# First version of a three-layer CIN kernel in raw Bass: five engine programs, split fp32r matmuls and hand-counted semaphores

A Trainium2 kernel in raw Bass, reviewed for correctness before it was run.

## The reference

~~~python
import numpy as np
import jax
import jax.numpy as jnp
def _softmax(x, axis=-1):
    return jax.nn.softmax(x, axis=axis)
def _gelu(x):
    return jax.nn.gelu(x, approximate=True)
def _silu(x):
    return jax.nn.silu(x)
def _sigmoid(x):
    return jax.nn.sigmoid(x)
def _layernorm(x, axis=-1, eps=1e-5):
    m = jnp.mean(x, axis=axis, keepdims=True)
    v = jnp.var(x, axis=axis, keepdims=True)
    return (x - m) / jnp.sqrt(v + eps)
def _scatter_add(tgt, idx, src, axis=0):
    return tgt.at[idx].add(src)
def _segment_sum(src, seg, n):
    return jax.ops.segment_sum(src, seg, n)
kernel_name = 'mk_rec_standalone_d1_rec_c916c6'
def setup_inputs(seed: int = 0):
    np.random.seed(seed)
    _w = jnp.asarray
    def _rec_inputs():
        import jax
        import jax.numpy as jnp
        _rk = jax.random.key(seed)
        r_embedded_features = -0.000611745 + 1.00059 * jax.random.normal(jax.random.fold_in(_rk, 1), (1024, 39, 16), jnp.float32)
        return r_embedded_features
    r_embedded_features = _rec_inputs()
    def _L0_rec_setup():
        import jax, jax.numpy as jnp
        import numpy as np
        B, F0, D = (4096, 39, 16)
        CIN = [128, 128, 128]
        def _cin_layer(X0, Xi, W, b):
            H = W.shape[0]
            F0_, Fi = (X0.shape[1], Xi.shape[1])
            Wr = W.reshape(H, F0_, Fi)
            return jnp.einsum('hjk,bjd,bkd->bhd', Wr, X0, Xi) + b[None, :, None]
        key = jax.random.key(seed)
        ks = jax.random.split(key, 4)
        x = jax.random.normal(ks[0], (B, F0, D), dtype=jnp.float32)
        fields = [F0] + CIN
        inp = {'embedded_features': x}
        for i in range(len(CIN)):
            cin = F0 * fields[i]
            cout = fields[i + 1]
            kw = jax.random.fold_in(ks[1], i)
            inp[f'W{i}'] = jax.random.normal(kw, (cout, cin), dtype=jnp.float32) / np.sqrt(cin)
            inp[f'b{i}'] = jnp.zeros((cout,), dtype=jnp.float32)
        return inp
    _L0_rec_all = _L0_rec_setup()
    _L0_rec_in = {k: v for k, v in _L0_rec_all.items() if k in ('W0', 'b0', 'W1', 'b1', 'W2', 'b2', )}
    del _L0_rec_all
    return {
        "r_embedded_features": r_embedded_features,
        "L0_rec_W0": _L0_rec_in["W0"],
        "L0_rec_b0": _L0_rec_in["b0"],
        "L0_rec_W1": _L0_rec_in["W1"],
        "L0_rec_b1": _L0_rec_in["b1"],
        "L0_rec_W2": _L0_rec_in["W2"],
        "L0_rec_b2": _L0_rec_in["b2"],
    }
def reference(r_embedded_features, L0_rec_W0, L0_rec_b0, L0_rec_W1, L0_rec_b1, L0_rec_W2, L0_rec_b2):
    import jax
    import jax.numpy as jnp
    def _L0_rec_ref(embedded_features, W0, b0, W1, b1, W2, b2):
        import jax, jax.numpy as jnp
        import numpy as np
        B, F0, D = (4096, 39, 16)
        CIN = [128, 128, 128]
        def _cin_layer(X0, Xi, W, b):
            H = W.shape[0]
            F0_, Fi = (X0.shape[1], Xi.shape[1])
            Wr = W.reshape(H, F0_, Fi)
            return jnp.einsum('hjk,bjd,bkd->bhd', Wr, X0, Xi) + b[None, :, None]
        X0 = embedded_features
        Ws = [(W0, b0), (W1, b1), (W2, b2)]
        Xi = X0
        res = []
        for W, b in Ws:
            Xi = _cin_layer(X0, Xi, W, b)
            res.append(Xi.sum(axis=2))
        return jnp.concatenate(res, axis=1)
    y = _L0_rec_ref(r_embedded_features, L0_rec_W0, L0_rec_b0, L0_rec_W1, L0_rec_b1, L0_rec_W2, L0_rec_b2)
    return y
_drawn_inputs = setup_inputs
def setup_inputs(seed=0):
    import zlib
    import numpy as np
    out = dict(_drawn_inputs(seed))
    spreads = {'L0_rec_b0': (0.0, 0.1), 'L0_rec_b1': (0.0, 0.1), 'L0_rec_b2': (0.0, 0.1)}
    factors = {}
    for name, (base, spread) in spreads.items():
        noise = np.random.default_rng([zlib.crc32(name.encode()), seed]).standard_normal(out[name].shape)
        drawn = base * np.exp(spread * noise) if base else spread * noise
        out[name] = jnp.asarray(drawn.astype(out[name].dtype))
    for name, factor in factors.items():
        out[name] = (out[name] * factor).astype(out[name].dtype)
    return out
~~~

## The kernel

A first version; none has passed the check yet.

The kernel computes the three Compressed Interaction Network layers for 1024 samples, in 32 macros of 512 (sample, embedding) columns, two macros per loop trip. Layer 0 uses the symmetry of the field products: 20 cyclic shifts packed three to a matmul, spread by a 0/1 matmul whose fp32r operand carries a high and a low part. Layer 1 runs three fp32r matmuls per chunk of four fields, and ScalarE, VectorE and GpSimd weigh and sum the results. Layer 2 first reduces over the embedding axis through a masked `diag` matmul, then contracts with W2 once per step, while layer 0 of the next macro is interleaved with layer 1 of the current one.

~~~python
from contextlib import ExitStack
import concourse.bass as bass
import numpy as np
from concourse import mybir
P = 128
BATCH, FIELDS, EMB = 1024, 39, 16
HID = 128
COLS = BATCH * EMB
TILE_B = P // EMB
MACRO = 512
TILES = MACRO // P
MACROS = COLS // MACRO
STEPS = MACROS // 2
STEP_B = 2 * TILES * TILE_B
COPIES = P // FIELDS
SHIFTS = (FIELDS + 1) // 2
GROUPS = -(-SHIFTS // COPIES)
LOW = 64
CJ = 4
CHUNKS = -(-FIELDS // CJ)
JX = FIELDS + 1
ACT_CHUNKS = (1, 3, 6, 8)
DVE_CHUNKS = tuple(c for c in range(CHUNKS) if c not in ACT_CHUNKS)
NA, ND = len(ACT_CHUNKS), len(DVE_CHUNKS)
MC = TILES * CHUNKS
BANKS = 4
SEL_AT = [3 + 9 * g // 2 for g in range(GROUPS)]
SUM_AT = [s + 4 for s in SEL_AT]
T_AT = 6
SAVE_AT = 8
R_AT = 3
F32 = mybir.dt.float32
F32R = mybir.dt.float32r
ALU = mybir.AluOpType
ACT = mybir.ActivationFunctionType
AX_X = mybir.AxisListType.X
def first_at(chunks, at):
    return min(t * CHUNKS + c for t in range(TILES) for c in chunks if t * CHUNKS + c >= at)
def cin_kernel(nc, x_sel, x_rep, x_row, spread, own, w0a, w0b, w1, w2, b0, b1, b2, out):
    with ExitStack() as ctx:
        def sb(name, shape, dt=F32):
            return ctx.enter_context(nc.sbuf_tensor(name, shape, dt))
        def psum(name, shape):
            return ctx.enter_context(nc.psum_tensor(name, shape, F32))
        def sem(name):
            return ctx.enter_context(nc.semaphore(name))
        y = [psum(f"y{b}", [P, CJ, HID]) for b in range(BANKS)]
        spread_ps = psum("spread_ps", [P, MACRO])
        x1_ps = psum("x1_ps", [P, MACRO])
        pair_ps = psum("pair_ps", [P, JX, TILE_B])
        r_ps = psum("r_ps", [P, STEP_B])
        w0_a = sb("w0_a", [P, GROUPS, HID])
        w0_b = sb("w0_b", [P, GROUPS, HID])
        w0_s = sb("w0_s", [P, GROUPS, HID])
        w1_f = sb("w1_f", [P, FIELDS, HID])
        w1_h = sb("w1_h", [P, FIELDS, HID], F32R)
        w1_l = sb("w1_l", [P, FIELDS, HID], F32R)
        w2_s = sb("w2_s", [P, FIELDS, HID])
        spread_f = sb("spread_f", [P, GROUPS, P])
        spread_r = sb("spread_r", [P, GROUPS, P], F32R)
        own_s = sb("own_s", [P, TILE_B])
        b0_s = sb("b0_s", [P, 1])
        b0_16 = sb("b0_16", [P, 1])
        b1_row = sb("b1_row", [P, HID])
        b2_s = sb("b2_s", [P, 1])
        b2_16 = sb("b2_16", [P, 1])
        xs_f = [sb(f"xs_f{p}", [P, MACRO]) for p in range(2)]
        xs_r = [sb(f"xs_r{p}", [P, MACRO], F32R) for p in range(2)]
        xs_l = sb("xs_l", [P, MACRO])
        xr = [sb(f"xr{p}", [P, MACRO]) for p in range(2)]
        xn = [sb(f"xn{p}", [P, TILES, JX]) for p in range(2)]
        z = [sb(f"z{p}", [P, MACRO]) for p in range(2)]
        x1_h = [sb(f"x1_h{p}", [P, MACRO], F32R) for p in range(2)]
        x1_l = [sb(f"x1_l{p}", [P, MACRO], F32R) for p in range(2)]
        acc_d = [sb(f"acc_d{p}", [P, CJ, HID]) for p in range(2)]
        acc_a = [sb(f"acc_a{p}", [P, CJ, HID]) for p in range(2)]
        prod = [sb(f"prod{p}", [P, CJ, HID]) for p in range(NA - 1)]
        x2 = [sb(f"x2_{p}", [P, HID]) for p in range(2)]
        diag = [sb(f"diag{p}", [P, JX, TILE_B]) for p in range(2)]
        pair = sb("pair", [P, JX, STEP_B])
        out0 = sb("out0", [P, BATCH + MACRO // EMB])
        out1 = sb("out1", [P, STEP_B + BATCH])
        out2 = sb("out2", [P, STEP_B + BATCH])
        s_consts = sem("s_consts")
        s_w1 = [sem(f"s_w1_{q}") for q in range(CHUNKS)]
        s_w2 = sem("s_w2")
        s_x = [sem(f"s_x{p}") for p in range(2)]
        s_xn = [sem(f"s_xn{p}") for p in range(2)]
        s_spread = sem("s_spread")
        s_w0 = sem("s_w0")
        s_w1h = sem("s_w1h")
        s_w1l = sem("s_w1l")
        s_b16 = sem("s_b16")
        s_zero = sem("s_zero")
        s_xhi = sem("s_xhi")
        s_xlo = sem("s_xlo")
        s_xs = sem("s_xs")
        s_sel = sem("s_sel")
        s_z = sem("s_z")
        s_sum0 = sem("s_sum0")
        s_x1h = sem("s_x1h")
        s_x1l = sem("s_x1l")
        s_out0 = sem("s_out0")
        s_y = [sem(f"s_y{b}") for b in range(BANKS)]
        s_dve = sem("s_dve")
        s_act = sem("s_act")
        s_chain = sem("s_chain")
        s_x2 = sem("s_x2")
        s_diag = sem("s_diag")
        s_pair = sem("s_pair")
        s_pair_sb = sem("s_pair_sb")
        s_r = sem("s_r")
        s_out1 = sem("s_out1")
        s_out2 = sem("s_out2")
        s_last = sem("s_last")
        s_store = sem("s_store")
        block = ctx.enter_context(nc.Block())
        CHAIN = NA + 1
        def dve_through(tile, c):
            return ND * (tile + 1) + DVE_CHUNKS.index(c) + 1
        def act_through(tile, c):
            return NA * (tile + 1) + ACT_CHUNKS.index(c) + 1
        @block.sync
        def _(sp):
            def load_x(g, par):
                sp.dma_start(xs_f[par][:, :], x_sel[:, bass.ds(g * MACRO, MACRO)]).then_inc(s_x[par], 16)
                sp.dma_start(xr[par][:, :], x_rep[:, bass.ds(g * MACRO, MACRO)]).then_inc(s_x[par], 16)
            def load_xn(g, par):
                sp.dma_start(xn[par][:, :, :].rearrange("p t j -> p (t j)"),
                             x_row[bass.ds(g * P, P), :]).then_inc(s_xn[par], 16)
            load_x(0, 0)
            for dst, src in ((spread_f[:, :, :], spread), (w0_a[:, :, :], w0a), (w0_b[:, :, :], w0b)):
                sp.dma_start(dst.rearrange("p g m -> p (g m)"), src).then_inc(s_consts, 16)
            sp.dma_start(own_s[:, :], own).then_inc(s_consts, 16)
            sp.dma_start(b0_s[:, :], b0.rearrange("(h o) -> h o", o=1)).then_inc(s_consts, 16)
            sp.dma_start(b2_s[:, :], b2.rearrange("(h o) -> h o", o=1)).then_inc(s_consts, 16)
            sp.dma_start(b1_row[:, :], b1.rearrange("(o h) -> o h", o=1).to_broadcast([P, HID])).then_inc(s_consts, 16)
            load_xn(0, 0)
            w1_v = w1.rearrange("k (j h) -> k j h", h=HID)
            for q in range(CHUNKS):
                js = slice(CJ * q, min(CJ * q + CJ, FIELDS))
                sp.dma_start(w1_f[:, js, :], w1_v[:, js, :]).then_inc(s_w1[q], 16)
            sp.dma_start(w2_s[:, :, :].rearrange("p j h -> p (j h)"), w2).then_inc(s_w2, 16)
            with sp.Fori(0, STEPS) as i:
                for a in range(2):
                    g, par = 2 * i + a + 1, (a + 1) % 2
                    sp.wait_ge(s_sum0, g - 1)
                    load_x(g, par)
                    sp.wait_ge(s_dve, TILES * ND * (g - 1) + ND)
                    sp.wait_ge(s_act, TILES * NA * (g - 1) + NA)
                    sp.wait_ge(s_diag, TILES * (g - 1) + 1)
                    load_xn(g, par)
            sp.wait_ge(s_last, 1)
            sp.dma_start(out[0], out0[:, 0:BATCH]).then_inc(s_store, 16)
            sp.wait_ge(s_out1, STEPS + 1)
            sp.dma_start(out[1], out1[:, STEP_B:]).then_inc(s_store, 16)
            sp.wait_ge(s_out2, STEPS + 1)
            sp.dma_start(out[2], out2[:, STEP_B:]).then_inc(s_store, 16)
            sp.wait_ge(s_store, 48)
        @block.tensor
        def _(pe):
            def spread_fields(g, par, t):
                if t == 0:
                    pe.wait_ge(s_xs, g + 1)
                pe.matmul(spread_ps[:, :], spread_r[:, t, :], xs_r[par][:, :],
                          start=True, stop=True).then_inc(s_sel, 1)
            def sum_products(g, par, t):
                pe.wait_ge(s_z, GROUPS * g + t + 1)
                if t == 0:
                    pe.wait_ge(s_out0, g)
                last = pe.matmul(x1_ps[:, :], w0_s[:, t, :], z[t % 2][:, :],
                                 start=(t == 0), stop=(t == GROUPS - 1))
                if t == GROUPS - 1:
                    last.then_inc(s_sum0, 1)
            def layer1(i, a, t, c):
                q = (a * TILES + t) * CHUNKS + c
                bank = q % BANKS
                tile, before = 2 * TILES * i + (q - BANKS) // CHUNKS, (q - BANKS) % CHUNKS
                if before in ACT_CHUNKS:
                    pe.wait_ge(s_act, act_through(tile, before))
                else:
                    pe.wait_ge(s_dve, dve_through(tile, before))
                js = slice(CJ * c, min(CJ * c + CJ, FIELDS))
                n = js.stop - js.start
                hi = x1_h[a][:, t * P:t * P + P]
                lo = x1_l[a][:, t * P:t * P + P]
                pe.matmul(y[bank][:, 0:n, :], hi, w1_h[:, js, :], start=True, stop=False)
                pe.matmul(y[bank][:, 0:n, :], hi, w1_l[:, js, :], start=False, stop=False)
                pe.matmul(y[bank][:, 0:n, :], lo, w1_h[:, js, :], start=False, stop=True).then_inc(s_y[bank], 1)
            def pair_sums(tile, par):
                pe.wait_ge(s_x2, tile + 2)
                pe.wait_ge(s_diag, tile + 2)
                pe.wait_ge(s_pair_sb, tile + 1)
                pe.matmul(pair_ps[:, :, :], x2[par][:, :], diag[par][:, :, :],
                          start=True, stop=True).then_inc(s_pair, 1)
            def layer2(i):
                pe.wait_ge(s_pair_sb, 2 * TILES * i + 1)
                pe.wait_ge(s_out2, i)
                for j in range(FIELDS):
                    last = pe.matmul(r_ps[:, :], w2_s[:, j, :], pair[:, j, :],
                                     start=(j == 0), stop=(j == FIELDS - 1))
                last.then_inc(s_r, 1)
            pe.wait_ge(s_spread, 1)
            pe.wait_ge(s_w0, 1)
            for t in range(GROUPS):
                spread_fields(0, 0, t)
                sum_products(0, 0, t)
            pe.wait_ge(s_w1h, CHUNKS)
            pe.wait_ge(s_w1l, CHUNKS)
            pe.wait_ge(s_w2, 16)
            pe.wait_ge(s_zero, 1)
            with pe.Fori(0, STEPS) as i:
                for a in range(2):
                    g = 2 * i + a + 1
                    pe.wait_ge(s_x1l, g)
                    for t in range(TILES):
                        for c in range(CHUNKS):
                            r = t * CHUNKS + c
                            if r in SUM_AT:
                                sum_products(g, 1 - a, SUM_AT.index(r))
                            if r in SEL_AT:
                                spread_fields(g, 1 - a, SEL_AT.index(r))
                            if c == T_AT:
                                u = a * TILES + t
                                pair_sums(2 * TILES * i + u - 1, (u + 1) % 2)
                            if (a, t, c) == (0, 1, R_AT):
                                layer2(i)
                            layer1(i, a, t, c)
            pair_sums(TILES * MACROS - 1, 1)
            layer2(STEPS)
        @block.scalar
        def _(act):
            def round_x(g, par, loads):
                act.wait_ge(s_x[par], loads)
                if not isinstance(g, int):
                    act.wait_ge(s_sum0, g - 1)
                act.activation(xs_r[par][:, :], xs_f[par][:, :], ACT.Copy).then_inc(s_xhi, 1)
            def place_low(g, par):
                act.wait_ge(s_xlo, g + 1)
                act.activation(xs_r[par][LOW:, :], xs_l[LOW:, :], ACT.Copy).then_inc(s_xs, 1)
            def round_x1(g, par):
                act.wait_ge(s_sum0, g + 1)
                act.activation(x1_h[par][:, :], x1_ps[:, :], ACT.Identity, bias=b0_s[:, 0:1]).then_inc(s_x1h, 1)
            def weigh(i, a, t, c):
                q = (a * TILES + t) * CHUNKS + c
                bank, use = q % BANKS, 2 * MC // BANKS * i + q // BANKS
                tile = 2 * TILES * i + a * TILES + t
                k = ACT_CHUNKS.index(c)
                if k == 0:
                    act.wait_ge(s_x2, tile)
                    dst = acc_a[t % 2]
                else:
                    act.wait_ge(s_chain, CHAIN * tile + k)
                    dst = prod[k - 1]
                act.wait_ge(s_y[bank], use + 1)
                for s in range(CJ):
                    last = act.activation(dst[:, s, :], y[bank][:, s, :], ACT.Copy,
                                          scale=xn[a][:, t, CJ * c + s:CJ * c + s + 1])
                last.then_inc(s_act, 1)
            def save_pair(tile, u):
                act.wait_ge(s_pair, tile + 2)
                act.activation(pair[:, :, TILE_B * u:TILE_B * u + TILE_B], pair_ps[:, :, :],
                               ACT.Copy).then_inc(s_pair_sb, 1)
            act.wait_ge(s_consts, 7 * 16)
            act.activation(spread_r[:, :, :], spread_f[:, :, :], ACT.Copy).then_inc(s_spread, 1)
            act.activation(prod[-1][:, 0, 0:TILE_B], own_s[:, :], ACT.Copy).then_inc(s_act, NA)
            round_x(0, 0, 32)
            place_low(0, 0)
            for q in range(CHUNKS):
                js = slice(CJ * q, min(CJ * q + CJ, FIELDS))
                act.wait_ge(s_w1[q], 16)
                act.activation(w1_h[:, js, :], w1_f[:, js, :], ACT.Copy).then_inc(s_w1h, 1)
                if q == CHUNKS // 2:
                    round_x1(0, 0)
            act.wait_ge(s_zero, 1)
            with act.Fori(0, STEPS) as i:
                for a in range(2):
                    g = 2 * i + a + 1
                    act.wait_ge(s_xn[a], 16 * i + 16)
                    round_x(g, 1 - a, 32 * (i + a) + 32)
                    for t in range(TILES):
                        for c in ACT_CHUNKS:
                            r = t * CHUNKS + c
                            if r == ACT_CHUNKS[1]:
                                place_low(g, 1 - a)
                            if r == first_at(ACT_CHUNKS, SUM_AT[-1] + 1):
                                round_x1(g, 1 - a)
                            if c == SAVE_AT:
                                u = a * TILES + t
                                if u == 1:
                                    act.wait_ge(s_out1, i + 1)
                                save_pair(2 * TILES * i + u - 1, (u - 1) % (2 * TILES))
                            weigh(i, a, t, c)
            save_pair(TILES * MACROS - 1, 2 * TILES - 1)
        @block.vector
        def _(dve):
            def product(g, par, t):
                dve.wait_ge(s_sel, GROUPS * g + t + 1)
                dve.tensor_tensor(z[t % 2][:, :], spread_ps[:, :], xr[par][:, :], ALU.mult).then_inc(s_z, 1)
            def low_x1(g, par):
                dve.wait_ge(s_x1h, g + 1)
                dve.scalar_tensor_tensor(out=x1_l[par][:, :], in0=x1_ps[:, :], scalar=b0_s[:, 0:1],
                                         in1=x1_h[par][:, :].bitcast(F32), op0=ALU.add,
                                         op1=ALU.subtract).then_inc(s_x1l, 1)
            def sum_x1(g):
                dve.tensor_reduce(out0[:, bass.ds(g * (MACRO // EMB), MACRO // EMB)],
                                  x1_ps[:, :].rearrange("h (b d) -> h b d", d=EMB), AX_X,
                                  ALU.add).then_inc(s_out0, 1)
            def weigh(i, a, t, c):
                q = (a * TILES + t) * CHUNKS + c
                bank, use = q % BANKS, 2 * MC // BANKS * i + q // BANKS
                tile = 2 * TILES * i + a * TILES + t
                k = DVE_CHUNKS.index(c)
                acc = acc_d[t % 2]
                if k == 0:
                    dve.wait_ge(s_x2, tile)
                else:
                    dve.wait_ge(s_dve, ND * (tile + 1) + k)
                dve.wait_ge(s_y[bank], use + 1)
                n = min(CJ, FIELDS - CJ * c)
                for s in range(n):
                    x = xn[a][:, t, CJ * c + s:CJ * c + s + 1]
                    if k == 0 and s > 0:
                        last = dve.tensor_scalar(acc[:, s, :], y[bank][:, s, :], x, None, ALU.mult)
                    else:
                        last = dve.scalar_tensor_tensor(out=acc[:, s, :], in0=y[bank][:, s, :], scalar=x,
                                                        in1=acc[:, s, :] if k else b1_row[:, :],
                                                        op0=ALU.mult, op1=ALU.add)
                last.then_inc(s_dve, 1)
            def save_out(i):
                dve.wait_ge(s_pair_sb, 2 * TILES * i + 1)
                dve.tensor_scalar(out1[:, bass.ds(i * STEP_B, STEP_B)], pair[:, FIELDS, :], 1.0, None,
                                  ALU.mult).then_inc(s_out1, 1)
            def save_out2(i):
                dve.wait_ge(s_r, i + 1)
                dve.tensor_scalar(out2[:, bass.ds(i * STEP_B, STEP_B)], r_ps[:, :], b2_16[:, 0:1], None,
                                  ALU.add).then_inc(s_out2, 1)
            dve.memset(pair[:, :, :], 0.0).then_inc(s_zero, 1)
            dve.memset(acc_d[1][:, 0, 0:2], 0.0).then_inc(s_dve, ND)
            dve.wait_ge(s_consts, 7 * 16)
            dve.tensor_tensor(w0_s[:, :, :], w0_a[:, :, :], w0_b[:, :, :], ALU.add).then_inc(s_w0, 1)
            dve.tensor_scalar(b0_16[:, :], b0_s[:, :], float(EMB), None, ALU.mult).then_inc(s_b16, 1)
            dve.tensor_scalar(b2_16[:, :], b2_s[:, :], float(EMB), None, ALU.mult).then_inc(s_b16, 1)
            dve.wait_ge(s_x[0], 32)
            for t in range(GROUPS):
                product(0, 0, t)
            low = 0
            for q in range(CHUNKS):
                js = slice(CJ * q, min(CJ * q + CJ, FIELDS))
                dve.wait_ge(s_w1h, q + 1)
                dve.tensor_tensor(w1_l[:, js, :], w1_f[:, js, :], w1_h[:, js, :].bitcast(F32),
                                  ALU.subtract).then_inc(s_w1l, 1)
            low_x1(0, 0)
            sum_x1(0)
            dve.wait_ge(s_b16, 2)
            with dve.Fori(0, STEPS) as i:
                for a in range(2):
                    g = 2 * i + a + 1
                    dve.wait_ge(s_xn[a], 16 * i + 16)
                    dve.wait_ge(s_x[1 - a], 32 * (i + a) + 32)
                    for t in range(TILES):
                        for c in DVE_CHUNKS:
                            r = t * CHUNKS + c
                            for k in range(GROUPS):
                                if r == first_at(DVE_CHUNKS, SEL_AT[k]):
                                    product(g, 1 - a, k)
                            if r == first_at(DVE_CHUNKS, SUM_AT[-1] + 2):
                                low_x1(g, 1 - a)
                                sum_x1(g)
                            if (a, t, c) == (0, 1, 2):
                                save_out(i)
                            if (a, t, c) == (0, 1, 7):
                                save_out2(i)
                            weigh(i, a, t, c)
            dve.wait_ge(s_out0, MACROS + 1)
            dve.tensor_scalar(out0[:, 0:BATCH], out0[:, 0:BATCH], b0_16[:, 0:1], None, ALU.add).then_inc(s_last, 1)
            save_out(STEPS)
            save_out2(STEPS)
        @block.gpsimd
        def _(pool):
            def low_x(g, par):
                pool.wait_ge(s_xhi, g + 1)
                pool.tensor_tensor(xs_l[:, :], xs_f[par][:, :], xs_r[par][:, :].bitcast(F32),
                                   ALU.subtract).then_inc(s_xlo, 1)
            def add(out_, in0, in1, done):
                pool.wait_ge(s_chain, done)
                return pool.tensor_tensor(out_, in0, in1, ALU.add)
            pool.memset(x2[1][:, :], 0.0).then_inc(s_x2, 1)
            pool.memset(diag[1][:, :, :], 0.0).then_inc(s_diag, 1)
            pool.memset(acc_a[1][:, 0, 0:2], 0.0).then_inc(s_chain, CHAIN)
            pool.wait_ge(s_x[0], 32)
            low_x(0, 0)
            pool.wait_ge(s_consts, 7 * 16)
            with pool.Fori(0, STEPS) as i:
                for a in range(2):
                    g = 2 * i + a + 1
                    pool.wait_ge(s_x[1 - a], 32 * (i + a) + 32)
                    low_x(g, 1 - a)
                    pool.wait_ge(s_xn[a], 16 * i + 16)
                    for t in range(TILES):
                        tile = 2 * TILES * i + a * TILES + t
                        par = t % 2
                        pool.wait_ge(s_pair, tile)
                        pool.tensor_tensor(diag[par][:, :, :],
                                           xn[a][:, t, :].unsqueeze(2).to_broadcast([P, JX, TILE_B]),
                                           own_s[:, :].unsqueeze(1).to_broadcast([P, JX, TILE_B]),
                                           ALU.mult).then_inc(s_diag, 1)
                        whole = acc_a[par][:, :, :]
                        chained = CHAIN * (tile + 1)
                        for k in range(NA - 1):
                            pool.wait_ge(s_act, act_through(tile, ACT_CHUNKS[k + 1]))
                            add(whole, whole, prod[k][:, :, :], chained + k).then_inc(s_chain, 1)
                        pool.wait_ge(s_dve, dve_through(tile, DVE_CHUNKS[-1]))
                        add(whole, whole, acc_d[par][:, :, :], chained + NA - 1).then_inc(s_chain, 1)
                        add(acc_a[par][:, 0:2, :], acc_a[par][:, 0:2, :], acc_a[par][:, 2:4, :],
                            chained + NA).then_inc(s_chain, 1)
                        add(x2[par][:, :], acc_a[par][:, 0, :], acc_a[par][:, 1, :],
                            chained + CHAIN).then_inc(s_x2, 1)
def kernel(r_embedded_features, L0_rec_W0, L0_rec_b0, L0_rec_W1, L0_rec_b1, L0_rec_W2, L0_rec_b2):
    import concourse.bacc as bacc
    from concourse.bass_utils import run_bass_kernel_spmd
    x = np.asarray(r_embedded_features)
    f32 = x.dtype
    columns = x.transpose(1, 0, 2).reshape(FIELDS, COLS)
    pad = MACRO
    x_sel = np.zeros((P, COLS + pad), f32)
    x_sel[:FIELDS, :COLS] = columns
    x_sel[LOW:LOW + FIELDS, :COLS] = columns
    x_rep = np.zeros((P, COLS + pad), f32)
    x_rep[:COPIES * FIELDS, :COLS] = np.tile(columns, (COPIES, 1))
    x_row = np.zeros((MACROS + 1, P, TILES, JX), f32)
    x_row[:MACROS, :, :, :FIELDS] = x.transpose(0, 2, 1).reshape(MACROS, TILES, P, FIELDS).transpose(0, 2, 1, 3)
    x_row[:, :, :, FIELDS] = 1.0
    w0 = np.asarray(L0_rec_W0).reshape(HID, FIELDS, FIELDS)
    spread = np.zeros((P, GROUPS, P), f32)
    w0a = np.zeros((P, GROUPS, HID), f32)
    w0b = np.zeros((P, GROUPS, HID), f32)
    for t in range(GROUPS):
        for c in range(COPIES):
            shift = COPIES * t + c
            if shift >= SHIFTS:
                continue
            for k in range(FIELDS):
                row, other = c * FIELDS + k, (k + shift) % FIELDS
                spread[other, t, row] = spread[LOW + other, t, row] = 1.0
                w0a[row, t] = w0[:, k, other]
                if shift:
                    w0b[row, t] = w0[:, other, k]
    own = np.repeat(np.eye(TILE_B, dtype=f32), EMB, axis=0)
    def by_k(w):
        return w.reshape(HID, FIELDS, HID).transpose(2, 1, 0).reshape(HID, FIELDS * HID)
    given = {
        "x_sel": x_sel, "x_rep": x_rep, "x_row": x_row.reshape((MACROS + 1) * P, TILES * JX),
        "spread": spread.reshape(P, -1), "own": own, "w0a": w0a.reshape(P, -1), "w0b": w0b.reshape(P, -1),
        "w1": by_k(np.asarray(L0_rec_W1)), "w2": by_k(np.asarray(L0_rec_W2)),
        "b0": np.asarray(L0_rec_b0), "b1": np.asarray(L0_rec_b1), "b2": np.asarray(L0_rec_b2),
    }
    given = {name: np.ascontiguousarray(a) for name, a in given.items()}
    nc = bacc.Bacc("TRN2", target_bir_lowering=False, num_devices=1)
    aps = [nc.dram_tensor(name, a.shape, mybir.dt.from_np(a.dtype), kind="ExternalInput").ap()
           for name, a in given.items()]
    out = nc.dram_tensor("out", (3, HID, BATCH), F32, kind="ExternalOutput").ap()
    cin_kernel(nc, *aps, out)
    got = run_bass_kernel_spmd(nc, [given], core_ids=[0]).results[0]["out"]
    return got.transpose(2, 0, 1).reshape(BATCH, 3 * HID)
~~~

## The check

The check is the build for the chip, then a run in the instruction-level simulator with its race detector on. The run must end, and the outputs must be finite and agree with the reference within bounds. The ways it can end:

A. it passes
B. a data race: two accesses to the same memory (SBUF, PSUM or DRAM) that nothing orders, a PSUM bank conflict among them
C. a semaphore race: a wait that different increments can meet, or an increment or clear that is not ordered with a wait and can change what the wait sees
D. deadlock or hang: instructions wait on each other for ever, whether the build finds the cycle, the simulator stops, or the run times out
E. NaN or inf turns up in an output or on the way
F. wrong values: finite, but they differ from the reference by more than the check allows
G. a read of memory that was never written or still holds another tile's data, or an access out of bounds
H. the build refuses the kernel: no space, an operand or instruction that the hardware rules do not allow, or a check of the builder such as low-precision accumulation
I. the chip stops the program with an error

## The review, before the run

Constants: 32 macros, 16 steps, 4 tiles per macro, 10 chunks per tile (ACT 4, DVE 6), 7 groups. `SEL_AT` is 3, 7, 12, 16, 21, 25, 30 and `SUM_AT` is 7, 11, 16, 20, 25, 29, 34.

**y banks.** `layer1` waits for the reader of chunk q-4. At i=0, q<4 the tile is -1, so the thresholds are at most 4 for `s_act` and 6 for `s_dve`. The preamble increments of NA and ND meet them. Readers wait `use + 1` with 20 uses per bank per step, which matches one `s_y` increment per chunk. Chunk 9 writes three slices and DVE reads three.

**spread_ps and z.** DVE runs the products at 4, 7, 12, 17, 22, 25, 30, each before the PE position that needs it. Every `spread_fields` follows the `sum_products` that waited for the previous product. GROUPS is odd, so z[0] is used by group 6 and then by group 0. The second write waits for `s_sel` from a matmul issued after the reader of the first.

**x1_ps.** ACT reads first, DVE reads after `s_x1h`, and PE restarts only after `pe.wait_ge(s_out0, g)`. The overwrite of `x1_h[1-a]` waits on `s_sum0`, which follows the old macro's matmuls in PE order.

**x loads.** `load_x(g)` waits `s_sum0 >= g-1`. That covers `low_x`, `place_low` and the products of macro g-2. The thresholds `32 * (i + a) + 32` match the load counts for both parities. `load_xn` waits for all three readers of macro g-2. The padded macro 32 fits x_sel, x_row and out0 (1056 columns).

**acc, prod, x2, diag.** `s_chain` starts at 5 and gains 5 per tile. ACT's `CHAIN * tile + k` is exactly the previous tile's read of `prod[k-1]`. `s_x2 >= tile` means tile-2 is finished, matching two buffers. Pool's `s_pair >= tile` covers PE's reads of x2 and diag. Pool's own chain waits on each predecessor, and DVE's accumulation waits on `s_dve`, so same-engine read-after-write is covered.

**pair.** `save_pair(8i, 0)` must not overwrite slot 0 before `layer2(i)` and `save_out(i)` have read it. ACT waits `s_out1 >= i+1` and `s_pair >= 8i+2`. The matmul behind that count is at r=16, after `layer2` at r=13 in PE order. The Trainium skill's "TensorE: Matmul & The Clock Gate" page says matmuls complete in program order, so this holds. The tail counts also close: `s_pair_sb` 129, `s_r` 17, `s_out0` 33.

**Deadlock.** The tightest point is PE r=3. It needs `s_xs`, hence ACT's `place_low`, hence Pool's `low_x`, hence Pool finishing the previous tile. Nothing in that chain needs PE beyond r=3. In the preamble, ACT stops at q=5 for `s_sum0`, while DVE issues all its products before its w1 loop.

**Uninitialised reads.** `pair`, `x2[1]` and `diag[1]` are zeroed before the dummy tile -1. Padding rows of `x_sel` and `x_rep` are zero.

**Layouts and numerics.** Shifts 0..19 of 39 fields cover each unordered pair once, and w0a + w0b holds both orders. `by_k` gives (k, j, h). Field 39 of xn is 1.0, so its pair column is out1. Biases enter as b0, 16·b0, b1 and 16·b2. Only the lo·lo term is dropped.

**Space and operands.** SBUF is about 167 KB of roughly 208 KiB per partition. There are 47 semaphores. No DVE instruction has two PSUM tensors, and Pool never touches PSUM.

**Least trust.** `pair_ps` (1280 B) and `r_ps` (256 B) would fit one bank. If the allocator packed them, DVE's `save_out2` read would have nothing ordering it against PE's `pair_sums` at r=16. That would be a collision by bank and quadrant, per the Trainium skill's "PSUM — Partial Sum Buffer" page. Eight PSUM tensors for eight banks suggest one bank each, but no line states the placement. The second doubt is at build: compute increments larger than 1 (`then_inc(s_act, NA)`) and the positional arguments of `tensor_reduce`.

A 0.62, B 0.11, C 0.03, D 0.05, E 0.01, F 0.05, G 0.02, H 0.10, I 0.01.

Forecast: A

## The result

The version passed the check.

## Why

The run passed, so the build, the race detector and the value check found nothing. No earlier try and no run with a part left out is shown. What follows is therefore read from the code, and every slip named below is not run.

**spread_ps.** PE may refill it only after DVE has multiplied the old contents. `SUM_AT` and `SEL_AT` share the positions 7, 16 and 25. There the code tests `if r in SUM_AT:` before `if r in SEL_AT:`, so `pe.wait_ge(s_z, GROUPS * g + t + 1)` for the old group comes before the next spread matmul. With those two tests swapped, the latest DVE step that PE has waited for before the spread at r=7 would be chunk 2. DVE's product 0 sits at r=4, so it would be unordered with that write.

**pair.** Slot 0 is rewritten once per step by `save_pair` at u=1. The DVE reader is covered by `act.wait_ge(s_out1, i + 1)`. The PE reader, `layer2(i)`, is covered only by position. It is issued at c=3 of that tile (`R_AT = 3`), before the `pair_sums` at c=6 whose increment brings `s_pair` to 8i+2. With `R_AT` at 6, `layer2` would be issued after that matmul, and the order would rest on ACT's `s_y` wait for chunk 6, whose matmuls are issued after `layer2`. With `R_AT` at 7 or more, that wait would no longer cover it either, and ACT could overwrite columns that PE still reads.

**y banks.** Each chunk waits for the reader of the chunk four places earlier. In the first four chunks that reader belongs to tile -1. The preamble increments `then_inc(s_act, NA)` and `then_inc(s_dve, ND)` meet those thresholds, which are at most 4 and 6. Each bank gets 20 chunks per step, which is the `2 * MC // BANKS * i` in both readers.

**GpSimd chain.** Each tile adds 3 + 1 + 1 = 5 to `s_chain`, equal to `CHAIN`. Pool's first add in tile 0 waits for 5, and only Pool increments `s_chain`, so the memset's `then_inc(s_chain, CHAIN)` is needed to start it. The same increment also orders a less visible pair. ACT's first write of `acc_a[1]`, in tile 1, waits for `s_x2 >= 1`, which the earlier `x2[1]` memset already meets. ACT's chunk-3 wait in tile 0, `s_chain >= 1`, can be met only by the `acc_a[1]` memset, so that memset finishes first.

**x loads.** Both loads of a macro add to the same `s_x[par]`. The thresholds ask for both in full (32 per macro). The next pair on that semaphore is issued only after `sp.wait_ge(s_sum0, g - 1)`, which comes after every use of the old pair. Increments of two macros therefore cannot mix.

**Values.** The dummy tile -1 is zero, and its results land in the first `STEP_B` columns of `out1` and `out2`, which the final stores skip. The padded macro 32 lands in columns 1024 to 1055 of `out0`, which are not stored either.

The pass also closes the two build doubts in the review: increments larger than 1 on compute instructions and the positional arguments of `tensor_reduce` were accepted.

Not settled: the numerical margin, and whether any of the waits could be dropped.

## On a chip

By the Trainium skill's "PSUM — Partial Sum Buffer" page, two engines on one bank and quadrant at the same time raise an error on the chip, and no line shown states that `pair_ps` and `r_ps` lie in different banks. Nothing shown says how closely the simulator's float32r rounding, on which the high and low split rests, follows the chip's.

## The review in hindsight

The forecast was right. The deciding step was counting each semaphore with its preamble increments and then asking which instruction carries the count. For `pair` it did not stop at `s_out1 >= i+1`. It noted that the matmul behind `s_pair >= 8i+2` is "at r=16, after `layer2` at r=13 in PE order". That closes the least obvious reuse in the kernel.

The place given least trust was well chosen. Nothing orders `save_out2` against the `pair_sums` at c=6 of the same tile, so safety there rests on the two tensors having separate banks. The review said so and did not claim a proof.

There are two gaps, neither of which changed the result. For the x loads it matched `32 * (i + a) + 32` to the load counts but did not say why two DMAs on one semaphore cannot be mistaken for a later pair. For the accumulators it cited `s_x2 >= tile` as the buffer guard. In tile 1 that wait is met by the `x2[1]` memset, which comes before the `acc_a[1]` memset, so the order there comes from other waits, the `s_chain` wait in tile 0 among them.

## What to carry to other kernels

When several engines are interleaved by fixed positions, list the reuses that no semaphore names directly and check which issue order protects them; a changed constant such as `R_AT` could break such a reuse while every count still adds up. Check preamble increments twice: that they meet the first trip's thresholds, and that the write carrying them is ordered before the buffer's first real use. Where two small PSUM tensors are touched by unordered engines, confirm that they occupy different banks.
